# Causal attention block with norms, then routed expert feed-forward layers

A Trainium2 kernel in Tile, and a series of changes to it. Each change is traced through the code, then its result is given.

The first phase walks B * HP head pairs in one software-pipelined loop: TensorE makes queries, scores and attention products, VectorE reduces, ScalarE takes exponentials, the two share the normalising, and GpSimd masks the bias tiles and computes the inverse roots. Beside the pairs, the loop loads and normalises x tiles of later sequences and finishes the output projection, norms and router logits of the previous one. The second phase finds a threshold per expert by counting, gathers the chosen tokens, runs two matrix layers built from block sums, and adds the results into `out` by accumulating scatters. Data hazards on tiles and DRAM are ordered by semaphores that the framework generates, and slots are recycled when a tile's last access is done. The `Pinned` wrappers additionally keep each instruction issued through them behind the one written just before it on its engine, pinned or not, while a ready unpinned one may overtake.

## The inputs

The reference program's inputs, by name, type and shape:

~~~text
x: float32 [16, 512, 512]
fside_16xSxS_0: float32 [16, 512, 512]
cond_64: float32 [16, 64]
mask_BxS_bk0: bool [16, 512]
L0_cond_g_in: float32 [512]
L0_cond_null_attn_bias: float32 [16]
L0_cond_Wq: float32 [512, 1024]
L0_cond_Wkv: float32 [512, 128]
L0_cond_Wo: float32 [1024, 512]
L0_cond_g_out: float32 [512]
L0_ffn_norm_weight: float32 [512]
L0_ffn_router_weight: float32 [16, 512]
L0_ffn_router_bias: float32 [16]
L0_ffn_fc1_weight: float32 [16, 2048, 512]
L0_ffn_fc1_bias: float32 [16, 2048]
L0_ffn_fc2_weight: float32 [16, 512, 2048]
L0_ffn_fc2_bias: float32 [16, 512]
~~~

## The kernel

This version passes the check below. Parts that the changes do not touch are left out, as marked.

~~~python
from contextlib import ExitStack
import concourse.bass as bass
import concourse.tile as tile
from concourse import mybir
from concourse.masks import make_identity
from concourse._compat import with_exitstack
F32 = mybir.dt.float32
BF16 = mybir.dt.bfloat16
F16 = mybir.dt.float16
I32 = mybir.dt.int32
U8 = mybir.dt.uint8
AF = mybir.ActivationFunctionType
ALU = mybir.AluOpType
AX = mybir.AxisListType
PSUM = bass.MemoryType.PSUM
DRAM = bass.MemoryType.DRAM
P = 128
EPS = 1e-5
BIG = float(2.0**100)
@with_exitstack
def tile_adaln_ffn(
    ctx: ExitStack,
# ... lines 23 to 41 left out
):
    nc = tc.nc
    B, N, D = x.shape
    H = 2 * bias.shape[0]
    DH = null_kv.shape[1]
    E, _, F = fc1.shape
    NT = B * N
    TT = NT // P
    CAP = NT // E
    DC = D // P
    FC = F // P
    QB = N // P
    HP = H // 2
    NC = P // E
    CR = TT // NC
    G = CAP // P
# ... lines 58 to 61 left out
    SW = off[-1] + ext[-1]
    PB = 3 * (QB - 1) + QB
    toff = [sum(QB - k for k in range(kb)) for kb in range(QB)]
    TB = SW // P
    SQ = 32
    SN = P // SQ
    x_t = x.rearrange("b n d -> (b n) d")
    out_t = out.rearrange("b n d -> (b n) d")
    dram = ctx.enter_context(tc.tile_pool(name="dram", bufs=1, space=DRAM))
    table = dram.tile([NT, D], F32, name="table")
    gtab = dram.tile([NT, E], F32, name="gtab")
    ctab = dram.tile([E * TT, P], F32, name="ctab")
    causal = dram.tile([HP, P, 2, SW], F32, name="causal")
    keep = ctx.enter_context(tc.tile_pool(name="keep", bufs=1))
    ident = keep.tile([P, P], F32, name="ident")
    make_identity(nc, ident)
    lt = keep.tile([P, E, TT], F32, name="lt")
    ones = keep.tile([P, P], F32, name="ones")
    nc.vector.memset(ones, 1.0)
    same = keep.tile([P, P], F32, name="same")
    same_v = same.rearrange("p (e c) -> p e c", c=NC)
    nc.gpsimd.affine_select(
        out=same_v, in_=ones.rearrange("p (e c) -> p e c", c=NC), pattern=[[-NC, E], [0, NC]],
        compare_op=ALU.is_ge, fill=0.0, base=0, channel_multiplier=1,
    )
    nc.gpsimd.affine_select(
        out=same_v, in_=same_v, pattern=[[NC, E], [0, NC]],
        compare_op=ALU.is_ge, fill=0.0, base=NC - 1, channel_multiplier=-1,
    )
    ahead_of = keep.tile([P, P], F32, name="ahead_of")
    nc.gpsimd.affine_select(
        out=ahead_of, in_=same, pattern=[[1, P]], compare_op=ALU.is_ge, fill=0.0,
        base=-1, channel_multiplier=-1,
    )
    same16 = keep.tile([P, P], F16, name="same16")
    nc.vector.tensor_copy(same16, same)
    ahead16 = keep.tile([P, P], F16, name="ahead16")
    nc.vector.tensor_copy(ahead16, ahead_of)
    bits = keep.tile([P, 31], I32, name="bits")
    for k in range(31):
        nc.vector.memset(bits[:, k : k + 1], 1 << k)
    class Pinned:
        def __init__(self, engine):
            self.engine = engine
        def __getattr__(self, name):
            made = getattr(self.engine, name)
            def call(*args, **kwargs):
                self.last = tc.keep_in_program_order(made(*args, **kwargs))
                return self.last
            return call
    te, ve, se, ge, sy = [
        Pinned(a) for a in (nc.tensor, nc.vector, nc.scalar, nc.gpsimd, nc.sync)
    ]
    with ExitStack() as st:
        const = st.enter_context(tc.tile_pool(name="const", bufs=1))
        work = st.enter_context(tc.tile_pool(name="work", bufs=2))
        xnp = st.enter_context(tc.tile_pool(name="xnp", bufs=QB))
        small = st.enter_context(tc.tile_pool(name="small", bufs=4))
        seq = st.enter_context(tc.tile_pool(name="seq", bufs=2))
        biasp = st.enter_context(tc.tile_pool(name="biasp", bufs=2))
        probs = st.enter_context(tc.tile_pool(name="probs", bufs=2))
        probd = st.enter_context(tc.tile_pool(name="probd", bufs=1))
        probt = st.enter_context(tc.tile_pool(name="probt", bufs=2))
        qap = st.enter_context(tc.tile_pool(name="qap", bufs=2))
        outp = st.enter_context(tc.tile_pool(name="outp", bufs=2 * HP - 2))
        ps_s = st.enter_context(tc.tile_pool(name="ps_s", bufs=4, space=PSUM))
        ps_t = st.enter_context(tc.tile_pool(name="ps_t", bufs=1, space=PSUM))
        ps_m = st.enter_context(tc.tile_pool(name="ps_m", bufs=3, space=PSUM))
        wkv_c = wkv.rearrange("(c p) n -> p c n", p=P)
        wvk_sb = const.tile([P, DC, 2 * DH], F32, name="wvk_sb")
        g_in_sb = const.tile([P, DC], F32, name="g_in_sb")
        wq_sb = const.tile([P, DC, H * DH], F32, name="wq_sb")
        nb_sb = const.tile([P, H], F32, name="nb_sb")
        nn_sb = const.tile([P, H], F32, name="nn_sb")
        vk_col = const.tile([P, 1], F32, name="vk_col")
        nv_col = const.tile([P, 1], F32, name="nv_col")
        wo_sb = const.tile([P, HP, D], F32, name="wo_sb")
        g_out_sb = const.tile([P, D], F32, name="g_out_sb")
        nw_sb = const.tile([P, D], F32, name="nw_sb")
        rw_sb = const.tile([P, DC, E], F32, name="rw_sb")
        rb_sb = const.tile([P, E], F32, name="rb_sb")
        x0 = {}
        for t in range(QB):
            x0[t] = work.tile([P, D], F32, name=f"x_0_{t}", tag="x" if t < 2 else "xf")
            nc.sync.dma_start(out=x0[t], in_=x_t[t * P : (t + 1) * P, :])
        for j in range(2):
            nc.scalar.dma_start(
                out=wvk_sb[:, :, j * DH : (j + 1) * DH], in_=wkv_c[:, :, (1 - j) * DH : (2 - j) * DH]
            )
        nc.scalar.dma_start(out=g_in_sb, in_=g_in)
        wq_c = wq.rearrange("(c p) n -> p c n", p=P)
        for cols in (slice(0, 2 * P), slice(2 * P, H * DH)):
            nc.scalar.dma_start(out=wq_sb[:, :, cols], in_=wq_c[:, :, cols])
        for j in range(2):
            nc.gpsimd.dma_start(
                out=vk_col[j * DH : (j + 1) * DH, :],
                in_=null_kv[1 - j].rearrange("(d o) -> d o", o=1),
            )
        nc.gpsimd.dma_start(out=nb_sb, in_=null_bias.partition_broadcast(P))
        for j in range(2):
            nc.gpsimd.dma_start(
                out=nv_col[j * DH : (j + 1) * DH, :], in_=null_kv[1].rearrange("(d o) -> d o", o=1)
            )
        def later_weights():
            ge.dma_start(out=wo_sb, in_=wo.rearrange("(c p) n -> p c n", p=P))
            ge.dma_start(out=g_out_sb, in_=g_out.partition_broadcast(P))
            ge.dma_start(out=nw_sb, in_=norm_w.partition_broadcast(P))
            ge.dma_start(out=rw_sb, in_=router_w.rearrange("(c p) e -> p c e", p=P))
            ge.dma_start(out=rb_sb, in_=router_b.partition_broadcast(P))
        mhalf = const.tile([P, 1], F32, name="mhalf")
        nc.vector.memset(mhalf, -0.5)
        one_sb = const.tile([P, P], BF16, name="one_sb")
# ... lines 174 to 177 left out
        for i in range(2):
            km = const.tile([P, N], BF16, name=f"km{i}")
            nc.vector.memset(km, 0.0)
            kms.append(km)
        class Norm:
            def __init__(self, tag):
                self.tag = tag
            def column(self, name, n=1):
                return small.tile([P, n], F32, name=f"{self.tag}_{name}", tag=f"{self.tag}_{name}")
            def inv_sqrt(self, src, mul):
                t = self.column("t")
                ve.tensor_scalar(t, src, mul, EPS, ALU.mult, ALU.add)
                r = self.column("r")
                ge.tensor_tensor(r, t, mhalf, ALU.pow)
                return r
            def measure(self, src):
                self.src = src
                s6 = self.column("s6", nc.vector.BN_STATS_DIM)
                ve.bn_stats(s6, src)
                self.mv = self.column("mv", nc.vector.BN_AGGR_DIM)
                ve.bn_aggr(self.mv, s6)
                self.r = self.inv_sqrt(self.mv[:, 1:2], 1.0)
            def apply(self, dst):
                ve.tensor_scalar(dst, self.src, self.mv[:, 0:1], self.r, ALU.subtract, ALU.mult)
        def load_bias(p):
            bt = biasp.tile([P, 2, SW], F32, name=f"bias_{p}", tag="bias")
            sy.dma_start(out=bt, in_=causal[p % HP] if p >= HP else bias[p])
            return bt
        def mask_bias(p, bt):
            with tc.issue_after(ge.last.ins):
                for q in range(QB):
                    diag = bt[:, :, off[q] + ext[q] - P : off[q] + ext[q]]
                    ge.affine_select(
                        out=diag, in_=diag, pattern=[[0, 2], [-1, P]],
                        compare_op=ALU.is_ge, fill=-BIG, base=0, channel_multiplier=1,
                    )
            ge.dma_start(out=causal[p], in_=bt)
        class Sequence:
            def __init__(self, b):
                self.b = b
                self.xts, self.xns, self.ots, self.xfs, self.zs, self.zps = {}, {}, [], {}, {}, {}
            def load(self, t):
                b = self.b
                rows = slice(b * N + t * P, b * N + (t + 1) * P)
                xt = work.tile([P, D], F32, name=f"x_{b}_{t}", tag="x")
                sy.dma_start(out=xt, in_=x_t[rows, :])
                self.xts[t] = xt
            def turn(self, t):
                if t == 0:
                    self.xnt = seq.tile([P, DC, N], F32, name=f"xnt_{self.b}", tag="xnt")
                odd = self.b == 0 and t % 2 == 1
                pool, tag = (ps_m, "m") if odd else (ps_t, "t")
                tp = pool.tile([P, DC, P], F32, name=f"xtp_{self.b}_{t}", tag=tag)
                for c in range(DC):
                    te.transpose(tp[:, c, :], self.xns[t][:, c * P : (c + 1) * P], ident)
                dst = self.xnt[:, :, t * P : (t + 1) * P]
                if odd:
                    for c in range(DC):
                        se.activation(dst[:, c, :], tp[:, c, :], AF.Copy, scale=g_in_sb[:, c : c + 1])
                else:
                    ve.tensor_tensor(
                        dst, tp, g_in_sb.unsqueeze(2).to_broadcast([P, DC, P]), ALU.mult
                    )
            def mask(self):
                m8 = small.tile([DH + 1, N], U8, name=f"m8_{self.b}", tag="m8", bufs=1)
                self.km = kms[self.b % 2]
                for r in (0, DH):
                    nc.sync.dma_start(out=m8[r : r + 1, :], in_=mask[self.b : self.b + 1, :])
                for r in (0, DH):
                    ve.tensor_scalar(
                        self.km[r : r + 1, :], m8[r : r + 1, :], BIG, -BIG, ALU.mult, ALU.add
                    )
            def keys_values(self, i):
                if i == 0:
                    self.ka = seq.tile([P, N], F32, name=f"ka_{self.b}", tag="ka")
                    self.vt = seq.tile([DH, N], F32, name=f"vt_{self.b}", tag="vt")
                toks = slice(i * N // 2, (i + 1) * N // 2)
                kp = ps_m.tile([P, N // 2], F32, name=f"kp_{self.b}_{i}", tag="m")
                for c in range(DC):
                    te.matmul(
                        kp, wvk_sb[:, c, :], self.xnt[:, c, toks], start=(c == 0), stop=(c == DC - 1)
                    )
                se.activation(self.ka[DH:, toks], kp[DH:, :], AF.Identity, bias=vk_col[DH:, :])
                ve.tensor_scalar(self.vt[:, toks], kp[:DH, :], vk_col[:DH, :], None, ALU.add)
                nc.sync.dma_start(out=self.ka[:DH, toks], in_=self.ka[DH:, toks])
            def turn_values(self):
                tp = ps_t.tile([P, QB, DH], F32, name=f"vtp_{self.b}", tag="t")
                for t in range(QB):
                    te.transpose(tp[:, t, :], self.vt[:, t * P : (t + 1) * P], ident[:DH, :DH])
                self.vp = seq.tile([P, QB, DH], F32, name=f"vp_{self.b}", tag="vp")
                se.copy(self.vp, tp)
            def project(self, t, i):
                b = self.b
                if i == 0:
                    self.zs[t] = work.tile([P, D], F32, name=f"z_{b}_{t}", tag="z")
                cols = slice(i * D // 2, (i + 1) * D // 2)
                op = ps_m.tile([P, D // 2], F32, name=f"op_{b}_{t}_{i}", tag="m")
                for c in range(HP):
                    te.matmul(
                        op, self.ots[c][:, t * P : (t + 1) * P], wo_sb[:, c, cols],
                        start=(c == 0), stop=(c == HP - 1),
                    )
                    if c == HP // 2 - 1:
                        yield
                se.copy(self.zs[t][:, cols], op)
            def project_part(self, t, cs):
                b = self.b
                op = ps_m.tile([P, D], F32, name=f"opp_{b}_{t}_{cs[0]}", tag="m")
                for c in cs:
                    te.matmul(
                        op, self.ots[c][:, t * P : (t + 1) * P], wo_sb[:, c, :],
                        start=(c == cs[0]), stop=(c == cs[-1]),
                    )
                if cs[0] == 0:
                    self.zps[t] = xnp.tile([P, D], F32, name=f"zp_{b}_{t}", tag="xn")
                    se.copy(self.zps[t], op)
                else:
                    self.zs[t] = self.zps[t]
                    ve.tensor_tensor(self.zs[t], op, self.zps[t], ALU.add)
            def turn_router(self, t):
                b = self.b
                xf = self.xfs.pop(t)
                self.rp = ps_m.tile([P, DC, P], F32, name=f"xfp_{b}_{t}", tag="m")
                for c in range(DC):
                    te.transpose(self.rp[:, c, :], xf[:, c * P : (c + 1) * P], ident)
                self.xft = work.tile([P, DC, P], F32, name=f"xft_{b}_{t}", tag="xft")
                se.copy(self.xft, self.rp)
            def logits(self, t):
                lp = self.rp[:, 0, :E]
                for c in range(DC):
                    te.matmul(
                        lp, self.xft[:, c, :], rw_sb[:, c, :], start=(c == 0), stop=(c == DC - 1)
                    )
                ve.tensor_tensor(lt[:, :, self.b * QB + t], lp, rb_sb, ALU.add)
        class InNorm:
            def __init__(self, sq, t):
                self.sq, self.t, self.norm = sq, t, Norm("ln")
            def a(self):
                self.norm.measure(self.sq.xts.pop(self.t))
            def b(self):
                xn = xnp.tile([P, D], F32, name=f"xn_{self.sq.b}_{self.t}", tag="xn")
                self.norm.apply(xn)
                self.sq.xns[self.t] = xn
            def c(self):
                pass
            d = root = c
        class OutNorm:
            def __init__(self, sq, t):
                self.sq, self.t, self.norm = sq, t, Norm("lo")
            def a(self):
                self.z = self.sq.zs.pop(self.t)
                self.norm.measure(self.z)
            def b(self, tail=False):
                self.norm.apply(self.z)
                (ve if tail else ge).tensor_tensor(self.z, self.z, g_out_sb, ALU.mult)
            def c(self):
                sq, t = self.sq, self.t
                self.xf = work.tile([P, D], F32, name=f"xf_{sq.b}_{t}", tag="xf")
                self.ss = small.tile([P, 1], F32, name=f"ss_{sq.b}_{t}", tag="ss")
                se.activation(self.xf, self.z, AF.Square, accum_out=self.ss)
            def root(self):
                self.rr = Norm("rms").inv_sqrt(self.ss, 1.0 / D)
            def d(self):
                sq, t = self.sq, self.t
                ve.scalar_tensor_tensor(self.xf, self.z, self.rr, nw_sb, ALU.mult, ALU.mult)
                row = sq.b * N + t * P
                nc.sync.dma_start(out=table[row : row + P, :], in_=self.xf)
                sq.xfs[t] = self.xf
        class Pair:
            def __init__(self, sq, hp):
                self.sq, self.hp = sq, hp
                self.name = f"{sq.b}_{hp}"
                self.sps = {}
            def queries(self):
                qp = ps_m.tile([P, N], F32, name=f"qp_{self.name}", tag="m")
                for c in range(DC):
                    te.matmul(
                        qp, wq_sb[:, c, self.hp * P : (self.hp + 1) * P], self.sq.xnt[:, c, :],
                        start=(c == 0), stop=(c == DC - 1),
                    )
                    if c == DC // 2 - 1:
                        yield
                self.qa = qap.tile([P, N], F32, name=f"qa_{self.name}", tag="qa")
                se.activation(self.qa, qp, AF.Copy, scale=scale)
            def scores(self, *blocks):
                sq = self.sq
                sps = [
                    ps_s.tile([P, N], F32, name=f"sp_{self.name}_{j}_{blocks[0]}", tag="s")
                    for j in range(2)
                ]
                halves = [slice(j * DH, (j + 1) * DH) for j in range(2)]
                at = 0
                for q in blocks:
# ... lines 371 to 383 left out
            def reduce(self, q, bias_t):
                if q == QB - 1:
                    self.pt = probs.tile([P, 2, PB, P], F32, name=f"p_{self.name}", tag="p")
                    self.nm = small.tile([P, 2, QB], F32, name=f"nm_{self.name}", tag="nm")
                    self.sm = small.tile([P, 2, QB], F32, name=f"sm_{self.name}", tag="sm")
                def blocks(a):
                    return a.rearrange("p (k c) -> p k c", c=P)
                for j in range(2):
# ... lines 392 to 397 left out
                    )
            def row(self, j, q):
                return self.pt[:, j, q : q + 3 * q + 1 : 3, :]
            def exps(self, q):
                for j in range(2):
                    cols = self.row(j, q)
                    se.activation(
                        cols, cols, AF.Exp, bias=self.nm[:, j, q : q + 1], scale=-1.0,
                        accum_out=self.sm[:, j, q : q + 1],
                    )
            def sums(self):
                hp = self.hp
                ne = small.tile([P, 2, QB], F32, name=f"ne_{self.name}", tag="ne")
                ve.tensor_tensor(
                    ne, self.nm, nb_sb[:, 2 * hp : 2 * hp + 2].unsqueeze(2).to_broadcast([P, 2, QB]),
                    ALU.add,
                )
                se.activation(ne, ne, AF.Exp)
                ve.tensor_tensor(self.sm, self.sm, ne, ALU.add)
                self.rs = small.tile([P, 2, QB], F32, name=f"rs_{self.name}", tag="rs")
                ve.reciprocal(self.rs, self.sm)
            def normalize(self, *qs):
                for q in qs:
                    for j in range(2):
                        cols, r = self.row(j, q), self.rs[:, j, q : q + 1]
                        if q > 0:
                            se.activation(cols, cols, AF.Copy, scale=r)
                        else:
                            ve.tensor_scalar_mul(cols, cols, r)
            def turn(self):
                self.squares = probd.tile([P, SN, 2, TB, SQ], F32, name=f"sq_{self.name}", tag="sq")
                for at, to, n in ((0, 0, 7), (8, 7, 2), (12, 9, 1)):
                    for j in range(2):
                        ve.transpose(
                            self.squares[:, :, j, to : to + n, :].rearrange("p b n i -> p n b i"),
                            self.pt[:, j, at : at + n, :].rearrange("p n (b i) -> p n b i", i=SQ),
                        )
                self.ptt = probt.tile([P, SN, 2, TB, SQ], F32, name=f"pt_{self.name}", tag="pt")
            def move(self, engine, some):
                for i in some:
                    a, b = divmod(i, SN)
                    engine.dma_start(
                        out=self.ptt[b * SQ : (b + 1) * SQ, a],
                        in_=self.squares[a * SQ : (a + 1) * SQ, b],
                    )
            def turn_last(self):
                self.ptt = probt.tile([P, SN, 2, TB, SQ], F32, name=f"pt_{self.name}", tag="pt")
                for j in range(2):
                    for i, kbs in enumerate(((0,), (1,), (2, 3))):
                        todo = [(kb, q) for kb in kbs for q in range(kb, QB)]
                        pool, tag = ((ps_t, "t"), (ps_s, "s"))[i % 2]
                        tp = pool.tile([P, len(todo), P], F32, name=f"tp_{j}_{i}", tag=tag)
# ... lines 450 to 458 left out
            def attend(self):
                ap = ps_m.tile([P, N], F32, name=f"ap_{self.name}", tag="m")
                for kb in range(QB):
                    for j in range(2):
                        te.matmul(
                            ap[j * DH : (j + 1) * DH, kb * P :], self.sq.vp[:, kb, :],
                            self.ptt[:, :, j, toff[kb] : toff[kb] + QB - kb, :].rearrange(
                                "p a n i -> p n a i"
                            ),
                            start=(kb == 0), stop=(kb == QB - 1),
                        )
                ot = outp.tile([P, N], F32, name=f"ot_{self.name}", tag="ot")
                se.activation(ot, ap, AF.Identity, bias=nv_col)
                self.sq.ots.append(ot)
        def steps(*parts):
            for part in parts:
                if hasattr(part, "__next__"):
                    yield from part
                else:
                    part()
                yield
        def some(todo, n=None):
            while n is None or n > 0:
                if next(todo, todo) is todo:
                    return
                n = None if n is None else n - 1
# ... lines 485 to 488 left out
        for b in range(B):
            at = b * HP
            if b:
                beside = (
                    {1: (0,), 2: (1,), 3: (2,), 4: (3,), 5: (4, 5), 6: (6,), 7: (7,)} if b < end
                    else {1: (0, 1), 2: (2, 3), 3: (4, 5), 4: (6, 7)}
                )
                for k, hs in beside.items():
                    halves[at + k] = [(b - 1, h) for h in hs]
                for t, k in enumerate((3, 5, 6, 8) if b < end else (2, 3, 4, 5)):
                    norms[at + k] = (b - 1, t)
                for t, k in enumerate((4, 6, 7, 10) if b < end else (3, 4, 5, 6)):
                    routes[at + k] = (b - 1, t)
            if b + 1 <= end:
                ts, ks, v = ((0, 1, 2, 3), (2, 4), 5) if b else ((1, 2, 3, 4), (3, 5), 6)
                for t, k in enumerate(ts):
                    first.setdefault(at + k, []).append(lambda b=b, t=t: seqs[b + 1].turn(t))
                for i, k in enumerate(ks):
                    first.setdefault(at + k, []).append(lambda b=b, i=i: seqs[b + 1].keys_values(i))
                first.setdefault(at + v, []).append(lambda b=b: seqs[b + 1].turn_values())
                first.setdefault(at + 4, []).append(lambda b=b: seqs[b + 1].mask())
            if b + 2 <= end:
                for t, k in enumerate((1, 2, 4, 7) if b else (4, 5, 6, 7)):
                    ins[at + k] = [(b + 2, t)]
        ins[0], ins[1] = [(1, 0), (1, 1)], [(1, 2), (1, 3)]
        for p, tiles in ins.items():
            loads.setdefault(max(p - 2, min(p - 1, 0)), []).extend(tiles)
        seqs[0].xts = x0
        biases = {0: load_bias(0)}
        for pair in ((0, 1), (2, 3)):
            begun = [InNorm(seqs[0], t) for t in pair]
            for n in begun:
                n.a()
            for n in begun:
                n.b()
        mask_bias(0, biases[0])
        ve.tensor_scalar_mul(vk_col, vk_col, -1.0)
        for t in range(QB):
            seqs[0].turn(t)
        ve.tensor_scalar_mul(nn_sb, nb_sb, -1.0)
        seqs[0].mask()
        for i in range(2):
            seqs[0].keys_values(i)
        seqs[0].turn_values()
        ahead = Pair(seqs[0], 0)
        some(ahead.queries())
        for b, t in loads.get(-1, ()):
            seqs[b].load(t)
        now, behind, turned, late = None, None, None, ()
        for p in range(B * HP + 1):
            b, hp = divmod(p, HP)
            now, ahead = ahead, None
            if p + 1 < B * HP:
                biases[p + 1] = load_bias(p + 1)
                ahead = Pair(seqs[(p + 1) // HP], (p + 1) % HP)
            bt = biases.pop(p, None)
            chains = [InNorm(seqs[c], t) for c, t in ins.get(p, ())]
            if p in norms:
                chains.append(OutNorm(seqs[norms[p][0]], norms[p][1]))
            second = steps(*[seqs[c].project(*divmod(h, 2)) for c, h in halves.get(p, ())])
            asked = ahead.queries() if ahead else steps()
            if now:
                now.scores(3)
                now.scores(2, 0)
                now.reduce(3, bt)
                now.exps(3)
                now.reduce(2, bt)
                now.reduce(0, bt)
                now.exps(2)
                now.exps(0)
            for n in late:
                n.root()
            if now and behind:
                behind.turn()
                behind.move(sy, range(6, SN * SN))
                behind.move(ge, range(6))
            if p + 1 < HP:
                mask_bias(p + 1, biases[p + 1])
            if p == 1:
                later_weights()
            if 0 <= p - HP < NT // P:
                rows = slice((p - HP) * P, (p - HP + 1) * P)
                sy.dma_start(out=out_t[rows, :], in_=x_t[rows, :])
            for c, t in loads.get(p, ()):
                seqs[c].load(t)
# ... lines 574 to 576 left out
            if now:
                now.scores(1)
            else:
                behind.turn_last()
            some(asked)
            if now:
                now.reduce(1, bt)
                now.exps(1)
            some(second, 1)
            if p in routes:
                seqs[routes[p][0]].turn_router(routes[p][1])
            for n in chains:
                n.a()
# ... lines 590 to 595 left out
            if now:
                now.normalize(0)
                now.normalize(3)
            for part in first.get(p, ()):
                part()
            if now:
                now.normalize(2, 1)
            some(second, 2)
            if p in routes:
                seqs[routes[p][0]].logits(routes[p][1])
            some(second)
            for n in chains:
                n.c()
            late = chains
            for t in {HP - 2: (0,), HP - 1: (1,), HP: (2, 3)}.get(p - end * HP, ()):
                seqs[end].project_part(t, range(early))
            if not now:
                behind.attend()
            turned, behind = behind, now
        last = seqs[end]
        ve, se, ge, sy = nc.vector, nc.scalar, nc.gpsimd, nc.sync
        for t in range(QB):
            last.project_part(t, range(early, HP))
            n = OutNorm(last, t)
            n.a()
            n.b(tail=True)
            n.c()
            n.root()
            n.d()
        for t in range(QB):
            last.turn_router(t)
            last.logits(t)
    wp1 = ctx.enter_context(tc.tile_pool(name="wp1", bufs=4))
    wp2 = ctx.enter_context(tc.tile_pool(name="wp2", bufs=4))
    w2t = ctx.enter_context(tc.tile_pool(name="w2t", bufs=1))
    rt = ctx.enter_context(tc.tile_pool(name="rt", bufs=1))
    FQ = 4
    FW = F // 2 // FQ
    def weights(e):
        w1, w2 = [], []
        for i in range(FQ):
            w = wp1.tile([P, DC, 2, FW], F32, name=f"w1_{e}_{i}", tag="w1")
# ... lines 638 to 643 left out
        for i in range(FQ):
            w = wp2.tile([P, 2, FW // P, D], F32, name=f"w2_{e}_{i}", tag="w2")
# ... lines 646 to 652 left out
    blk = rt.tile([P, E, G], F32, name="blk")
    ridx = rt.tile([P, E, G], I32, name="ridx")
    slot = rt.tile([P, G], F32, name="slot")
    nc.gpsimd.iota(slot, pattern=[[P, G]], base=0, channel_multiplier=1,
                   allow_small_or_imprecise_dtypes=True)
    e64 = rt.tile([P, E, G], F32, name="e64")
    nc.gpsimd.iota(e64, pattern=[[TT, E], [0, G]], base=0, channel_multiplier=0,
                   allow_small_or_imprecise_dtypes=True)
    b1_sb = rt.tile([P, E, FC], F32, name="b1_sb")
    nc.sync.dma_start(out=b1_sb, in_=fc1_b.rearrange("p (e c) -> p e c", e=E))
    sel = w2t.tile([P, CR, P], F32, name="sel", tag="t2")
    gate = w2t.tile([P, E, TT], F32, name="gate", tag="t3")
    first = weights(0)
    xg_p = ctx.enter_context(tc.tile_pool(name="xg_p", bufs=1))
    sp = ctx.enter_context(tc.tile_pool(name="sp", bufs=2))
    hid = ctx.enter_context(tc.tile_pool(name="hid", bufs=FC // 2))
    yp = ctx.enter_context(tc.tile_pool(name="yp", bufs=3))
    te, ve, ge = [Pinned(a) for a in (nc.tensor, nc.vector, nc.gpsimd)]
    def find(e):
        cg = sp.tile([P, G, P], F32, name=f"cg_{e}", tag="cg", bufs=1)
        for g in range(G):
            ge.indirect_dma_start(
                out=cg[:, g, :], out_offset=None, in_=ctab[:, :],
                in_offset=bass.IndirectOffsetOnAxis(ap=ridx[:, e, g : g + 1], axis=0),
            )
        return cg
    def locate(e, cg):
        ve.tensor_tensor(cg, cg, slot.unsqueeze(2).to_broadcast([P, G, P]), ALU.is_le)
        wi = sp.tile([P, G], F32, name=f"wi_{e}", tag="wi")
        ve.tensor_reduce(wi, cg, AX.X, ALU.add)
        tok = sp.tile([P, G], I32, name=f"tok_{e}", tag="tok", bufs=3)
        ve.scalar_tensor_tensor(tok, blk[:, e, :], float(P), wi, ALU.mult, ALU.add)
        return tok
    def fetch(e, tok):
        xg = xg_p.tile([P, G, D], F32, name=f"xg_{e}", tag="xg")
        for g in range(G):
            ge.indirect_dma_start(
                out=xg[:, g, :], out_offset=None, in_=table[:, :],
                in_offset=bass.IndirectOffsetOnAxis(ap=tok[:, g : g + 1], axis=0),
            )
        return xg
    HC, HD, HT = FC // 2, DC // 2, CAP // 2
    def weight_sums(e, i, w):
        a = [[w[:, k * HD : (k + 1) * HD, h] for k in range(2)] for h in range(2)]
        t = wp1.tile([P, 3, HD, FW], F32, name=f"ws_{e}_{i}", tag="ws", bufs=3)
        s1, (s2, s3, s4) = a[1][0], [t[:, n] for n in range(3)]
        return (a, (s1, s2, s3, s4)), [
            lambda: ve.tensor_tensor(s3, a[0][0], a[1][0], ALU.subtract),
            lambda: ve.tensor_tensor(s1, a[1][0], a[1][1], ALU.add),
            lambda: ve.tensor_tensor(s2, s1, a[0][0], ALU.subtract),
            lambda: ve.tensor_tensor(s4, a[0][1], s2, ALU.subtract),
        ]
    def each(todo):
        for part in todo:
            part()
    with ExitStack() as st:
        big = st.enter_context(tc.tile_pool(name="big", bufs=1))
        sm = st.enter_context(tc.tile_pool(name="sm", bufs=2))
        ps_c = st.enter_context(tc.tile_pool(name="ps_c", bufs=2, space=PSUM))
        ps_w = st.enter_context(tc.tile_pool(name="ps_w", bufs=2, space=PSUM))
        CN = CR * P
        l2 = big.tile([P, CR, P], F32, name="l2")
        lt_v = lt.rearrange("p e (c r) -> p (e c) r", r=CR)
        for i in range(CR // 4):
            tp = ps_w.tile([P, 4, P], F32, name=f"ltp_{i}", tag="w")
# ... lines 718 to 724 left out
        def count(flags, than, op, red):
            nc.vector.tensor_scalar(flags, l2, than, None, op, ALU.add, accum_out=red)
        gt = sel.rearrange("p r i -> p (r i)")
        cand = None
        for k in range(31, -1, -1):
            red = sm.tile([P, 1], F16, name=f"red_{k}", tag="red")
            count(gt, 0.0 if cand is None else cand.bitcast(F32), ALU.is_ge, red)
            cnt = ps_c.tile([P, 1], F32, name=f"cnt_{k}", tag="cnt")
            nc.tensor.matmul(cnt, same16, red, start=True, stop=True)
            nxt = sm.tile([P, 1], I32, name=f"cand_{k}", tag="cand", bufs=3)
# ... lines 735 to 737 left out
            else:
                if k > 0:
                    up = sm.tile([P, 1], I32, name=f"up_{k}", tag="up")
# ... lines 741 to 743 left out
                back = sm.tile([P, 1], I32, name=f"back_{k}", tag="back")
# ... lines 745 to 750 left out
        eq = big.tile([P, CN], F32, name="eq")
        red2 = sm.tile([P, 2], F16, name="red2")
        count(gt, thr, ALU.is_gt, red2[:, 0:1])
        count(eq, thr, ALU.is_equal, red2[:, 1:2])
        offp = ps_c.tile([P, 3], F32, name="offp", tag="offp", bufs=1)
        nc.tensor.matmul(offp[:, 0:2], ahead16, red2, start=True, stop=True)
        nc.tensor.matmul(offp[:, 2:3], same16, red2[:, 0:1], start=True, stop=True)
        offs = sm.tile([P, 2], F32, name="offs")
        nc.vector.tensor_copy(offs, offp[:, 0:2])
        room = sm.tile([P, 1], F32, name="room")
# ... lines 761 to 764 left out
        s_eq = big.tile([P, CN], F32, name="s_eq")
        ve.tensor_tensor_scan(s_eq, one_v, eq, 0.0, ALU.mult, ALU.add)
        upto = big.tile([P, CR, P], F32, name="upto")
# ... lines 768 to 774 left out
        def tile_ends(es):
# ... lines 776 to 781 left out
            ends = ps_w.tile([P, n, TT], F32, name=f"ends_{es.start}", tag="w")
# ... lines 783 to 787 left out
        def slot_tiles(e, ends):
            flags = hid.tile([P, G, TT], F32, name=f"flags_{e}", tag="h")
            ve.tensor_tensor(
                flags, ends.unsqueeze(1).to_broadcast([P, G, TT]),
                slot.unsqueeze(2).to_broadcast([P, G, TT]), ALU.is_le,
            )
            ve.tensor_reduce(blk[:, e, :], flags, AX.X, ALU.add)
            ve.tensor_tensor(ridx[:, e, :], blk[:, e, :], e64[:, e, :], ALU.add)
# ... lines 796 to 798 left out
        for es in (slice(1, E // 2), slice(E // 2, E)):
            ends = tile_ends(es)
            kept = yp.tile([P, es.stop - es.start, TT], F32, name=f"kept_{es.start}", tag="y")
# ... lines 802 to 815 left out
    xe_p = ctx.enter_context(tc.tile_pool(name="xe_p", bufs=1))
    up = ctx.enter_context(tc.tile_pool(name="up", bufs=1))
    hsp = ctx.enter_context(tc.tile_pool(name="hsp", bufs=FC // 4))
    ps_x = ctx.enter_context(tc.tile_pool(name="ps_x", bufs=1, space=PSUM))
    ps_a = ctx.enter_context(tc.tile_pool(name="ps_a", bufs=2, space=PSUM))
    ps_r = ctx.enter_context(tc.tile_pool(name="ps_r", bufs=3, space=PSUM))
    def other_slot_tiles(i):
        es, kept = groups[i]
        for g in range(G):
            flags = sp.tile([P, es.stop - es.start, TT], F32, name=f"flags_{i}_{g}", tag="cg", bufs=1)
            ve.tensor_scalar(flags, kept, slot[:, g : g + 1], None, ALU.is_le)
            ve.tensor_reduce(blk[:, es, g], flags, AX.X, ALU.add)
        ve.tensor_tensor(ridx[:, es, :], blk[:, es, :], e64[:, es, :], ALU.add)
    def over_e(a):
        return a.unsqueeze(1).to_broadcast([P, E, TT])
    def shares():
        top = sp.tile([P, TT], F32, name="top", bufs=1)
# ... lines 833 to 837 left out
        for i in range(CR // 4):
            tp = ps_x.tile([P, 4, P], F32, name=f"selp_{i}", tag="x")
# ... lines 840 to 844 left out
        gs = sp.tile([P, TT], F32, name="gs", bufs=1)
        ve.tensor_reduce(gs, gate.rearrange("p e t -> p t e"), AX.X, ALU.add)
        none = sp.tile([P, TT], F32, name="none", bufs=1)
# ... lines 848 to 850 left out
        share = w2t.tile([P, TT, E], F32, name="share", tag="t4")
# ... lines 852 to 854 left out
    class Expert:
        def __init__(self, e, ws):
            self.e = e
            self.w1, self.w2 = ws
            self.sums, self.hs, self.hsums = {}, {}, {}
        def load_b2(self):
            self.b2 = sp.tile([P, D], F32, name=f"b2_{self.e}", tag="b2", bufs=1)
            nc.sync.dma_start(out=self.b2, in_=fc2_b[self.e].partition_broadcast(P))
        def turn(self, g):
            if g == 0:
                self.xe = xe_p.tile([P, DC, CAP], F32, name=f"xe_{self.e}", tag="xe")
            tp = ps_x.tile([P, DC, P], F32, name=f"xgp_{self.e}_{g}", tag="x")
            for c in range(DC):
                te.transpose(tp[:, c, :], self.xg[:, g, c * P : (c + 1) * P], ident)
            dst = self.xe[:, :, g * P : (g + 1) * P]
            if self.e == 0 and g % 2 == 1:
                nc.scalar.copy(dst, tp)
            else:
                ve.tensor_copy(dst, tp)
        def slot_sums(self):
            b = [[self.xe[:, i * HD : (i + 1) * HD, j * HT : (j + 1) * HT] for j in range(2)]
                 for i in range(2)]
            t = xe_p.tile([P, 3, HD, HT], F32, name=f"xt_{self.e}", tag="xt")
# ... lines 878 to 883 left out
        def weight_sums(self, i):
            self.sums[i], todo = weight_sums(self.e, i, self.w1[i])
            return todo
        def first_layer(self, m, beside):
# ... lines 888 to 890 left out
            def product(out, w, x, start=True):
                for r in range(2):
                    for c in range(HD):
                        te.matmul(
                            out[:, r, :], w[:, c, r * P : (r + 1) * P], x[:, c, :],
                            start=start and r == c == 0, stop=(c == HD - 1),
                            skip_group_check=not start or r > 0,
                        )
            def bank(pool, tag, of):
                return pool.tile([P, 2, HT], F32, name=f"{of}_{name}", tag=tag)
            def gelu(a, h, r):
                f = h * HC + 2 * m + r
                nc.scalar.activation(a[0], a[1], AF.Gelu, bias=b1_sb[:, self.e, f : f + 1])
# ... lines 904 to 907 left out
            u2 = up.tile([P, 2, HT], F32, name=f"u2_{name}", tag="u2")
# ... lines 909 to 914 left out
            u3 = up.tile([P, 2, HT], F32, name=f"u3_{name}", tag="u3")
            ve.tensor_tensor(u3, u2, pd, ALU.add)
            low, high = self.hs[m] = [
                hid.tile([P, 2, CAP], F32, name=f"h_{self.e}_{h}_{m}", tag="h") for h in range(2)
# ... lines 919 to 935 left out
        def hidden_sums(self, m):
            low, high = self.hs[m]
            a = [[h[:, :, j * HT : (j + 1) * HT] for h in (low, high)] for j in range(2)]
            t = hsp.tile([P, 3, 2, HT], F32, name=f"hs_{self.e}_{m}", tag="hs")
# ... lines 940 to 947 left out
        def second_sums(self, m):
            w = self.w2[m]
            b = [[w[:, h, :, j * D // 2 : (j + 1) * D // 2] for j in range(2)] for h in range(2)]
            if m == 0:
                self.t2 = [
                    w2t.tile([P, FQ, FW // P, D // 2], F32, name=f"w2t_{self.e}_{i}", tag=f"t{i}")
# ... lines 954 to 964 left out
        def second_layer(self, i, beside):
# ... lines 966 to 979 left out
            def bank(pool, tag):
                return pool.tile([P, D // 2], F32, name=f"{tag}_y_{name}_{done}", tag=tag)
            def finish(half, y):
                ve.tensor_tensor(y, y, self.b2, ALU.add)
                g = half * G // 2 + i
                nc.scalar.activation(y, y, AF.Copy, scale=self.gg[:, g, self.e : self.e + 1])
                ge.indirect_dma_start(
                    out=out_t,
                    out_offset=bass.IndirectOffsetOnAxis(ap=self.tok[:, g : g + 1], axis=0),
                    in_=y[:, :], in_offset=None, compute_op=ALU.add,
                )
# ... lines 991 to 994 left out
            u2 = up.tile([P, D // 2], F32, name=f"u2_y_{name}", tag="u2")
# ... lines 996 to 1000 left out
            u3 = up.tile([P, D // 2], F32, name=f"u3_y_{name}", tag="u3")
            ve.tensor_tensor(u3, u2, pd, ALU.add)
            y1 = yp.tile([P, D], F32, name=f"y1_{name}", tag="y")
# ... lines 1004 to 1009 left out
            y0 = yp.tile([P, D], F32, name=f"y0_{name}", tag="y")
# ... lines 1011 to 1022 left out
    def some_share():
        next(share)
    for e in range(E):
# ... lines 1026 to 1029 left out
        def place(n):
            if n < E:
                toks[n] = locate(n, cgs.pop(n))
        def next_tokens():
            if nxt:
                nxt.tok = toks.pop(e + 1)
                nxt.xg = fetch(e + 1, nxt.tok)
        def gates():
            now.gg = sp.tile([P, G, E], F32, name=f"gg_{e}", tag="gg")
            for g in range(G):
                ge.indirect_dma_start(
                    out=now.gg[:, g, :], out_offset=None, in_=gtab[:, :],
                    in_offset=bass.IndirectOffsetOnAxis(ap=now.tok[:, g : g + 1], axis=0),
                )
# ... lines 1044 to 1067 left out
        besides = [{}, {}]
        def beside(i, n, part, *args):
            besides[i].setdefault(n, []).append(lambda: part(*args))
        def find_late():
            if e + 2 < E:
                cgs[e + 2] = find(e + 2)
# ... lines 1074 to 1087 left out
def kernel(**inputs):
# ... lines 1089 to 1091 left out
    def a(name):
        return np.asarray(inputs[name])
    E, F, D = a("L0_ffn_fc1_weight").shape
# ... lines 1095 to 1120 left out
    for name, value in given:
        value = np.ascontiguousarray(value)
        arrays[f"in_{name}_dram"] = value
        args.append(
            nc.dram_tensor(
# ... lines 1126 to 1128 left out
    args.append(
        nc.dram_tensor("out_0_dram", a("x").shape, mybir.dt.float32, kind="ExternalOutput").ap()
# ... lines 1131 to 1136 left out
~~~

## The check

Each version is built for the chip and then run in the instruction-level simulator with its race detector on. The run must end, and the outputs must be finite and agree with the reference within bounds. A version can fail by a data race (a PSUM bank conflict among them), a semaphore race, a deadlock, NaN or inf, wrong values, a read of memory that it has not written, or a refusal by the build. The simulator fills memory that was never written with NaN and refuses most reads of bytes that still belong to an earlier tile. Tile gives a tile its slot at its first write; tiles of one tag take their slots in the order in which the code first writes them, while other ready work may be reordered; a deadlock over slots is found when the kernel is built.

## Change 1, to the kernel above

~~~diff
--- before.py
+++ after.py
@@ -220,7 +220,7 @@
                 b = self.b
                 rows = slice(b * N + t * P, b * N + (t + 1) * P)
                 xt = work.tile([P, D], F32, name=f"x_{b}_{t}", tag="x")
-                sy.dma_start(out=xt, in_=x_t[rows, :])
+                nc.sync.dma_start(out=xt, in_=x_t[rows, :])
                 self.xts[t] = xt
             def turn(self, t):
                 if t == 0:
@@ -512,7 +512,7 @@
                     ins[at + k] = [(b + 2, t)]
         ins[0], ins[1] = [(1, 0), (1, 1)], [(1, 2), (1, 3)]
         for p, tiles in ins.items():
-            loads.setdefault(max(p - 2, min(p - 1, 0)), []).extend(tiles)
+            loads.setdefault(max(p - 2, -1), []).extend(tiles)
         seqs[0].xts = x0
         biases = {0: load_bias(0)}
         for pair in ((0, 1), (2, 3)):
@@ -541,6 +541,8 @@
             if p + 1 < B * HP:
                 biases[p + 1] = load_bias(p + 1)
                 ahead = Pair(seqs[(p + 1) // HP], (p + 1) % HP)
+            for c, t in loads.get(p, ()):
+                seqs[c].load(t)
             bt = biases.pop(p, None)
             chains = [InNorm(seqs[c], t) for c, t in ins.get(p, ())]
             if p in norms:
~~~

The change puts `Sequence.load` on unpinned `nc.sync`, keys loads at `max(p - 2, -1)`, and adds a load loop at the top of each iteration while the existing one stays. Two things are to be checked: whether the four loads at key -1 can wait for "x" slots without blocking `load_bias(1)`, and whether repeated loads of a block fit the two "x" slots and leave `xts` valid.

`max(p - 2, -1)` is -1 for p = 0 and for p = 1, so x_1_0 to x_1_3 are all written before the loop. Tag "x" has two slots. x_1_0 and x_1_1 take them, and x_1_2 waits for `apply` in iteration 0's `InNorm` chain. `load_bias` still calls `sy.dma_start`, and `tc.keep_in_program_order` holds that DMA at its written place on the sync queue, behind the four loads, although these are plain `nc.sync`.

`apply` needs `self.r` from `ge.tensor_tensor(r, t, mhalf, ALU.pow)`. On pinned `ge`, `mask_bias(p + 1, biases[p + 1])` comes before it and needs bias_1. bias_1 has a free slot but stands behind x_1_2, which closes the circle. TensorE runs on until pair 1's `scores(3)` and `scores(2, 0)` hold all four "s" slots.

Repeated loads start at p = 2, for `ins[4]`. The unread copy frees its slot after its own DMA and `xts[t]` keeps the later tile, so they cost only traffic. The build deadlocks before them.

Verdict: it deadlocks.

Result: the version deadlocked.

~~~text
DeadlockException: Deadlock detected!
Tile x_1_2_324 (needed by I-325, InstDMACopy from kernel.py::223) is waiting for a slot of tag 'x' of pool 'work' (bufs=2); all of that tag's slots are held by x_1_0_320, x_1_1_322.
Tile m8_2_1965 (needed by I-1966, InstDMACopy from kernel.py::245) is waiting for a slot of tag 'm8' of pool 'small' (bufs=1); all of that tag's slots are held by m8_1_940.
Tile sp_0_1_0_1_503 (needed by I-505, InstMatmult from kernel.py::109) is waiting for a slot of tag 's' of pool 'ps_s' (bufs=4); all of that tag's slots are held by sp_0_1_0_2_433, sp_0_1_0_3_427, sp_0_1_1_2_434, sp_0_1_1_3_428.
If the tiles on a line above must be live at the same time, raise bufs= for their tag or give some of them another tag.
  line 1134, in kernel: with tile.TileContext(nc) as tc:
~~~

## Change 2, to the kernel above

~~~diff
--- before.py
+++ after.py
@@ -512,7 +512,7 @@
                     ins[at + k] = [(b + 2, t)]
         ins[0], ins[1] = [(1, 0), (1, 1)], [(1, 2), (1, 3)]
         for p, tiles in ins.items():
-            loads.setdefault(max(p - 2, min(p - 1, 0)), []).extend(tiles)
+            loads.setdefault(max(p - 2, -1), []).extend(tiles)
         seqs[0].xts = x0
         biases = {0: load_bias(0)}
         for pair in ((0, 1), (2, 3)):
@@ -541,6 +541,8 @@
             if p + 1 < B * HP:
                 biases[p + 1] = load_bias(p + 1)
                 ahead = Pair(seqs[(p + 1) // HP], (p + 1) % HP)
+            for c, t in loads.get(p, ()):
+                seqs[c].load(t)
             bt = biases.pop(p, None)
             chains = [InNorm(seqs[c], t) for c, t in ins.get(p, ())]
             if p in norms:
@@ -569,8 +571,6 @@
             if 0 <= p - HP < NT // P:
                 rows = slice((p - HP) * P, (p - HP + 1) * P)
                 sy.dma_start(out=out_t[rows, :], in_=x_t[rows, :])
-            for c, t in loads.get(p, ()):
-                seqs[c].load(t)
             for n in late:
                 n.d()
             some(asked, 1)
~~~

The change keys the x loads at `max(p - 2, -1)` and moves the load loop to the top of each iteration, leaving the loads on pinned `sy`. Two things are to be checked: whether the later loads on `sy` get "x" slots without needing the `behind.move` copies queued after them, and whether the four loads at key -1 get slots without needing `load_bias(1)` queued after them.

A load at the top of iteration p fetches the tile of `ins[p + 2]`. With two "x" slots it waits at most for the `InNorm` chain of iteration p. That chain reads x, VectorE statistics and a GpSimd pow; `behind.move(sy, range(6, SN * SN))` writes `ptt`, which `attend` reads. `behind.turn()` needs `squares` free, so it waits for the copies of iteration p - 1, whose preceding load was served by chain p - 1. The later loads hold.

Keys p = 0 and p = 1 both become -1, so x_1_0 to x_1_3 precede `load_bias(1)` on pinned `sy`. x_1_0 and x_1_1 fill both slots. x_1_2 needs `apply` of iteration 0, which needs the pow on `ge`. In `ge` order that pow follows `mask_bias(p + 1, biases[p + 1])`, whose `affine_select` needs bias_1. The DMA of bias_1 is queued behind x_1_2 on `sy`.

No member can move. TensorE goes on to pair 1, fills the four "s" slots with `scores(3)` and `scores(2, 0)`, and stops at `scores(1)`: a deadlock.

Verdict: it deadlocks.

Result: the version deadlocked.

~~~text
DeadlockException: Deadlock detected!
Tile m8_2_1951 (needed by I-1952, InstDMACopy from kernel.py::245) is waiting for a slot of tag 'm8' of pool 'small' (bufs=1); all of that tag's slots are held by m8_1_934.
Tile x_1_2_324 (needed by I-325, InstDMACopy from kernel.py::109) is waiting for a slot of tag 'x' of pool 'work' (bufs=2); all of that tag's slots are held by x_1_0_320, x_1_1_322.
Tile sp_0_1_0_1_503 (needed by I-505, InstMatmult from kernel.py::109) is waiting for a slot of tag 's' of pool 'ps_s' (bufs=4); all of that tag's slots are held by sp_0_1_0_2_433, sp_0_1_0_3_427, sp_0_1_1_2_434, sp_0_1_1_3_428.
If the tiles on a line above must be live at the same time, raise bufs= for their tag or give some of them another tag.
  line 1132, in kernel: with tile.TileContext(nc) as tc:
~~~

## Change 3, to the kernel above

~~~diff
--- before.py
+++ after.py
@@ -105,10 +105,7 @@
             self.engine = engine
         def __getattr__(self, name):
             made = getattr(self.engine, name)
-            def call(*args, **kwargs):
-                self.last = tc.keep_in_program_order(made(*args, **kwargs))
-                return self.last
-            return call
+            return lambda *args, **kwargs: tc.keep_in_program_order(made(*args, **kwargs))
     te, ve, se, ge, sy = [
         Pinned(a) for a in (nc.tensor, nc.vector, nc.scalar, nc.gpsimd, nc.sync)
     ]
@@ -201,16 +198,15 @@
                 ve.tensor_scalar(dst, self.src, self.mv[:, 0:1], self.r, ALU.subtract, ALU.mult)
         def load_bias(p):
             bt = biasp.tile([P, 2, SW], F32, name=f"bias_{p}", tag="bias")
-            sy.dma_start(out=bt, in_=causal[p % HP] if p >= HP else bias[p])
+            nc.sync.dma_start(out=bt, in_=causal[p % HP] if p >= HP else bias[p])
             return bt
         def mask_bias(p, bt):
-            with tc.issue_after(ge.last.ins):
-                for q in range(QB):
-                    diag = bt[:, :, off[q] + ext[q] - P : off[q] + ext[q]]
-                    ge.affine_select(
-                        out=diag, in_=diag, pattern=[[0, 2], [-1, P]],
-                        compare_op=ALU.is_ge, fill=-BIG, base=0, channel_multiplier=1,
-                    )
+            for q in range(QB):
+                diag = bt[:, :, off[q] + ext[q] - P : off[q] + ext[q]]
+                ge.affine_select(
+                    out=diag, in_=diag, pattern=[[0, 2], [-1, P]],
+                    compare_op=ALU.is_ge, fill=-BIG, base=0, channel_multiplier=1,
+                )
             ge.dma_start(out=causal[p], in_=bt)
         class Sequence:
             def __init__(self, b):
@@ -220,7 +216,7 @@
                 b = self.b
                 rows = slice(b * N + t * P, b * N + (t + 1) * P)
                 xt = work.tile([P, D], F32, name=f"x_{b}_{t}", tag="x")
-                sy.dma_start(out=xt, in_=x_t[rows, :])
+                nc.sync.dma_start(out=xt, in_=x_t[rows, :])
                 self.xts[t] = xt
             def turn(self, t):
                 if t == 0:
@@ -512,7 +508,7 @@
                     ins[at + k] = [(b + 2, t)]
         ins[0], ins[1] = [(1, 0), (1, 1)], [(1, 2), (1, 3)]
         for p, tiles in ins.items():
-            loads.setdefault(max(p - 2, min(p - 1, 0)), []).extend(tiles)
+            loads.setdefault(max(p - 2, -1), []).extend(tiles)
         seqs[0].xts = x0
         biases = {0: load_bias(0)}
         for pair in ((0, 1), (2, 3)):
@@ -541,6 +537,8 @@
             if p + 1 < B * HP:
                 biases[p + 1] = load_bias(p + 1)
                 ahead = Pair(seqs[(p + 1) // HP], (p + 1) % HP)
+            for c, t in loads.get(p, ()):
+                seqs[c].load(t)
             bt = biases.pop(p, None)
             chains = [InNorm(seqs[c], t) for c, t in ins.get(p, ())]
             if p in norms:
@@ -569,8 +567,6 @@
             if 0 <= p - HP < NT // P:
                 rows = slice((p - HP) * P, (p - HP + 1) * P)
                 sy.dma_start(out=out_t[rows, :], in_=x_t[rows, :])
-            for c, t in loads.get(p, ()):
-                seqs[c].load(t)
             for n in late:
                 n.d()
             some(asked, 1)
~~~

The change removes `Pinned.last` and the `issue_after` block, unpins the DMAs of `load_bias` and `load`, and issues x loads earlier, at the top of each iteration. Two things are to be checked: whether `load_bias` reads `causal[p % HP]` only after the store in `mask_bias` has landed, and whether the four loads at key -1 can wait for "x" slots while `bias_1` still arrives.

`causal` is a tile of the `dram` pool. `mask_bias(p, bt)` writes `causal[p]` for p = 0 to HP - 1, the last of them in iteration HP - 2. The first reader is `load_bias(HP)`, written in iteration HP - 1. The store and the load name the same DRAM tile, so the load carries a wait for the store's semaphore. Its full count means the data has landed, as the Trainium skill says under "DMA: Bandwidth & Descriptors". The queue position of the load adds nothing to that. The `affine_select` writes precede the store on pinned `ge`.

x_1_0 and x_1_1 fill the two "x" slots, so x_1_2 waits for `apply` in iteration 0. `load_bias(1)` is now plain `nc.sync`; `biasp` has a second slot free, and ready work may overtake a waiting load. bias_1 arrives, `mask_bias` of bias_1 runs, the pow behind it on `ge` gives `self.r`, and `apply` releases both slots. The next pinned `sy` work, the copies of `behind.move` at p = 1, then finds x_1_2 and x_1_3 served.

Verdict: it passes the check.

Result: the version passed the check.

## Change 4, on top of change 3

~~~diff
--- before.py
+++ after.py
@@ -106,9 +106,7 @@
         def __getattr__(self, name):
             made = getattr(self.engine, name)
             return lambda *args, **kwargs: tc.keep_in_program_order(made(*args, **kwargs))
-    te, ve, se, ge, sy = [
-        Pinned(a) for a in (nc.tensor, nc.vector, nc.scalar, nc.gpsimd, nc.sync)
-    ]
+    te, ve, se, ge = [Pinned(a) for a in (nc.tensor, nc.vector, nc.scalar, nc.gpsimd)]
     with ExitStack() as st:
         const = st.enter_context(tc.tile_pool(name="const", bufs=1))
         work = st.enter_context(tc.tile_pool(name="work", bufs=2))
@@ -207,7 +205,8 @@
                     out=diag, in_=diag, pattern=[[0, 2], [-1, P]],
                     compare_op=ALU.is_ge, fill=-BIG, base=0, channel_multiplier=1,
                 )
-            ge.dma_start(out=causal[p], in_=bt)
+            nc.sync.dma_start(out=causal[p], in_=bt)
+            return bt
         class Sequence:
             def __init__(self, b):
                 self.b = b
@@ -558,7 +557,7 @@
                 n.root()
             if now and behind:
                 behind.turn()
-                behind.move(sy, range(6, SN * SN))
+                behind.move(nc.sync, range(6, SN * SN))
                 behind.move(ge, range(6))
             if p + 1 < HP:
                 mask_bias(p + 1, biases[p + 1])
@@ -566,7 +565,7 @@
                 later_weights()
             if 0 <= p - HP < NT // P:
                 rows = slice((p - HP) * P, (p - HP + 1) * P)
-                sy.dma_start(out=out_t[rows, :], in_=x_t[rows, :])
+                nc.sync.dma_start(out=out_t[rows, :], in_=x_t[rows, :])
             for n in late:
                 n.d()
             some(asked, 1)
@@ -609,7 +608,7 @@
                 behind.attend()
             turned, behind = behind, now
         last = seqs[end]
-        ve, se, ge, sy = nc.vector, nc.scalar, nc.gpsimd, nc.sync
+        ve, se, ge = nc.vector, nc.scalar, nc.gpsimd
         for t in range(QB):
             last.project_part(t, range(early, HP))
             n = OutNorm(last, t)
~~~

The change drops the pinned `sy`, issues its remaining DMAs on plain `nc.sync`, and moves the `causal` store from `ge` to `nc.sync`, with `mask_bias` returning `bt`. Two things are to be checked: whether the unpinned copies from `squares` to `ptt` get slots and finish before `attend` reads them, and whether the `causal[p]` store follows all the `affine_select` writes and precedes the later `load_bias`.

`move` makes SN * SN = 16 copies per pair, ten on `nc.sync` and six on `ge`. Each reads `squares`, written by `ve.transpose`, and writes a part of `ptt`, read by the `te.matmul` of `attend`. The framework tracks both tiles, so every copy waits for the transposes and the matmuls wait for all sixteen copies, pinned or not. `squares` has one slot: the next pair's transposes wait for the sixteen reads. `ptt` has two, given out pair by pair. A copy on `nc.sync` needs nothing but `squares` and its `ptt` slot, and without the pin no waiting "x" load stands in front of it.

The store `nc.sync.dma_start(out=causal[p], in_=bt)` reads all of `bt`, including the QB diagonal blocks that `affine_select` rewrites, so it waits for all of them. `load_bias` reads `causal[p % HP]` from p = HP on; this is a read after that write on one DRAM tile and waits for the store's completion. The store is also an access of `bt`, so the bias slot is not reused under it. Both printed callers ignore the returned `bt`.

Verdict: it passes the check.

Result: the version passed the check.

## Change 5, on top of change 3

~~~diff
--- before.py
+++ after.py
@@ -217,23 +217,18 @@
                 rows = slice(b * N + t * P, b * N + (t + 1) * P)
                 xt = work.tile([P, D], F32, name=f"x_{b}_{t}", tag="x")
                 nc.sync.dma_start(out=xt, in_=x_t[rows, :])
+                nc.sync.dma_start(out=out_t[rows, :], in_=xt)
                 self.xts[t] = xt
             def turn(self, t):
                 if t == 0:
                     self.xnt = seq.tile([P, DC, N], F32, name=f"xnt_{self.b}", tag="xnt")
-                odd = self.b == 0 and t % 2 == 1
-                pool, tag = (ps_m, "m") if odd else (ps_t, "t")
-                tp = pool.tile([P, DC, P], F32, name=f"xtp_{self.b}_{t}", tag=tag)
+                tp = ps_t.tile([P, DC, P], F32, name=f"xtp_{self.b}_{t}", tag="t")
                 for c in range(DC):
                     te.transpose(tp[:, c, :], self.xns[t][:, c * P : (c + 1) * P], ident)
-                dst = self.xnt[:, :, t * P : (t + 1) * P]
-                if odd:
-                    for c in range(DC):
-                        se.activation(dst[:, c, :], tp[:, c, :], AF.Copy, scale=g_in_sb[:, c : c + 1])
-                else:
-                    ve.tensor_tensor(
-                        dst, tp, g_in_sb.unsqueeze(2).to_broadcast([P, DC, P]), ALU.mult
-                    )
+                ve.tensor_tensor(
+                    self.xnt[:, :, t * P : (t + 1) * P], tp,
+                    g_in_sb.unsqueeze(2).to_broadcast([P, DC, P]), ALU.mult,
+                )
             def mask(self):
                 m8 = small.tile([DH + 1, N], U8, name=f"m8_{self.b}", tag="m8", bufs=1)
                 self.km = kms[self.b % 2]
~~~

The change makes `load` also store `xt` to `out_t`, beside the existing copy from `x_t`, and sends every `Sequence.turn` through `ps_t` and VectorE. Two things are to be checked: whether both writes to each row of `out_t` land before the accumulating `indirect_dma_start` in `finish`, and whether the single "t" slot of `ps_t` can serve all turns in the pinned order.

`load` fills `xt` by one DMA and stores it to `out_t[rows, :]` by another, which waits for the first because it reads `xt`. The loop's copy writes the same rows from `x_t`, so both writers carry identical bytes. All name the same DRAM rows, hence the two writes are ordered, and the scatter with `compute_op=ALU.add` in `finish`, written after both, waits for their semaphores. Sequence 0 comes from `x0` and has the loop's copy alone. The new store is one more access of `xt`; besides `xt` it waits at most for the loop's copy of the same rows where that is written earlier, so the "x" slot is merely held until it completes.

A turn writes one tile of tag "t" by `DC` transposes on pinned `te`, and one multiply on pinned `ve` reads it. The transposes of the next turn wait for that multiply, which stands in `ve` order ahead of anything that needs them. `turn_values` shares the slot and `se.copy(self.vp, tp)` frees it. The pools keep 4 + 1 + 3 = 8 banks, and the multiply has one PSUM input, `tp`, beside `g_in_sb` in SBUF.

Verdict: it passes the check.

Result: the version passed the check.

## Change 6, on top of change 3

~~~diff
--- before.py
+++ after.py
@@ -140,7 +140,7 @@
         x0 = {}
         for t in range(QB):
             x0[t] = work.tile([P, D], F32, name=f"x_0_{t}", tag="x" if t < 2 else "xf")
-            nc.sync.dma_start(out=x0[t], in_=x_t[t * P : (t + 1) * P, :])
+            sy.dma_start(out=x0[t], in_=x_t[t * P : (t + 1) * P, :])
         for j in range(2):
             nc.scalar.dma_start(
                 out=wvk_sb[:, :, j * DH : (j + 1) * DH], in_=wkv_c[:, :, (1 - j) * DH : (2 - j) * DH]
@@ -216,7 +216,7 @@
                 b = self.b
                 rows = slice(b * N + t * P, b * N + (t + 1) * P)
                 xt = work.tile([P, D], F32, name=f"x_{b}_{t}", tag="x")
-                nc.sync.dma_start(out=xt, in_=x_t[rows, :])
+                sy.dma_start(out=xt, in_=x_t[rows, :])
                 self.xts[t] = xt
             def turn(self, t):
                 if t == 0:
@@ -238,7 +238,7 @@
                 m8 = small.tile([DH + 1, N], U8, name=f"m8_{self.b}", tag="m8", bufs=1)
                 self.km = kms[self.b % 2]
                 for r in (0, DH):
-                    nc.sync.dma_start(out=m8[r : r + 1, :], in_=mask[self.b : self.b + 1, :])
+                    sy.dma_start(out=m8[r : r + 1, :], in_=mask[self.b : self.b + 1, :])
                 for r in (0, DH):
                     ve.tensor_scalar(
                         self.km[r : r + 1, :], m8[r : r + 1, :], BIG, -BIG, ALU.mult, ALU.add
@@ -255,7 +255,7 @@
                     )
                 se.activation(self.ka[DH:, toks], kp[DH:, :], AF.Identity, bias=vk_col[DH:, :])
                 ve.tensor_scalar(self.vt[:, toks], kp[:DH, :], vk_col[:DH, :], None, ALU.add)
-                nc.sync.dma_start(out=self.ka[:DH, toks], in_=self.ka[DH:, toks])
+                sy.dma_start(out=self.ka[:DH, toks], in_=self.ka[DH:, toks])
             def turn_values(self):
                 tp = ps_t.tile([P, QB, DH], F32, name=f"vtp_{self.b}", tag="t")
                 for t in range(QB):
@@ -337,7 +337,7 @@
                 sq, t = self.sq, self.t
                 ve.scalar_tensor_tensor(self.xf, self.z, self.rr, nw_sb, ALU.mult, ALU.mult)
                 row = sq.b * N + t * P
-                nc.sync.dma_start(out=table[row : row + P, :], in_=self.xf)
+                sy.dma_start(out=table[row : row + P, :], in_=self.xf)
                 sq.xfs[t] = self.xf
         class Pair:
             def __init__(self, sq, hp):
~~~

The change pins the x, mask, `ka` and `table` DMAs to program order on `sy`, leaving `load_bias` on unpinned `nc.sync`. Two things are to be checked: whether the key -1 loads, waiting on `sy` for "x" slots, hold back nothing that the `InNorm` freeing those slots needs, and whether later loads on `sy` can always issue before the `behind.move` and `ka` copies queued after them.

On `sy` the key -1 loads follow the x0, mask and `ka` DMAs of sequence 0. x_1_0 and x_1_1 take the two "x" slots and x_1_2 waits for `apply` in iteration 0. That needs the pow on `ge`, written after `mask_bias(p + 1, biases[p + 1])`, which needs bias_1. `load_bias` uses plain `nc.sync`, so bias_1 may overtake the waiting load, and `biasp` has a free slot for it. The pow runs, `apply` releases both slots, and x_1_2 and x_1_3 issue. The next work on `sy`, the `behind.move` copies, comes only at p = 1.

Later, a load written at the top of iteration p is for `ins[p + 2]`; two slots make it wait at most for chain p. The DMAs behind it write `ptt`, read by `attend`, `ka`, read as keys of the next sequence, `m8`, `table` and `out_t`; the chain reads none of these. `behind.turn()` of iteration p needs `squares` free, hence the copies of p - 1. These stand behind a load that chain p - 1 served, so every wait points back.

Verdict: it passes the check.

Result: the version passed the check.

## Change 7, on top of change 4

~~~diff
--- before.py
+++ after.py
@@ -205,8 +205,7 @@
                     out=diag, in_=diag, pattern=[[0, 2], [-1, P]],
                     compare_op=ALU.is_ge, fill=-BIG, base=0, channel_multiplier=1,
                 )
-            nc.sync.dma_start(out=causal[p], in_=bt)
-            return bt
+            ge.dma_start(out=causal[p], in_=bt)
         class Sequence:
             def __init__(self, b):
                 self.b = b
~~~

The change moves the `causal` store in `mask_bias` from unpinned `nc.sync` to pinned `ge` and drops the returned `bt`. Two things are to be checked: whether the store can issue at its place in the `ge` order without waiting on later `ge` work, and whether `load_bias` for `p >= HP`, on unpinned `nc.sync`, reads `causal[p % HP]` only after that store has landed.

In `mask_bias` the QB `ge.affine_select` calls and then `ge.dma_start(out=causal[p], in_=bt)` stand in pinned order. The store reads `bt`, so it waits for the bias load and for those selects, all written before it. Its target `causal[p]` has no reader until `load_bias` reaches p = HP. Later `ge` work, such as the pow of the `InNorm` chain, stands behind the store and is not an input to it. The bias load is plain `nc.sync` with two slots, so no waiting x load holds it back. The store can issue at its place.

Program order alone would not finish the selects: the Trainium skill, "GPSIMD Engine Reference", says consecutive Pool instructions are no barrier. Here the framework's dependency on `bt` supplies the wait. Likewise `load_bias` names `causal[p % HP]`, a part of the DRAM tile that the store wrote earlier in the program, so its DMA waits for the store's completion semaphore although the two sit on different queues. Both calls of `mask_bias` ignored the returned `bt`.

Verdict: it passes the check.

Result: the version passed the check.

## Change 8, on top of change 6

~~~diff
--- before.py
+++ after.py
@@ -198,7 +198,7 @@
                 ve.tensor_scalar(dst, self.src, self.mv[:, 0:1], self.r, ALU.subtract, ALU.mult)
         def load_bias(p):
             bt = biasp.tile([P, 2, SW], F32, name=f"bias_{p}", tag="bias")
-            nc.sync.dma_start(out=bt, in_=causal[p % HP] if p >= HP else bias[p])
+            sy.dma_start(out=bt, in_=causal[p % HP] if p >= HP else bias[p])
             return bt
         def mask_bias(p, bt):
             for q in range(QB):
@@ -238,7 +238,7 @@
                 m8 = small.tile([DH + 1, N], U8, name=f"m8_{self.b}", tag="m8", bufs=1)
                 self.km = kms[self.b % 2]
                 for r in (0, DH):
-                    sy.dma_start(out=m8[r : r + 1, :], in_=mask[self.b : self.b + 1, :])
+                    nc.sync.dma_start(out=m8[r : r + 1, :], in_=mask[self.b : self.b + 1, :])
                 for r in (0, DH):
                     ve.tensor_scalar(
                         self.km[r : r + 1, :], m8[r : r + 1, :], BIG, -BIG, ALU.mult, ALU.add
~~~

The change pins the `load_bias` DMA to program order on `sy` and returns the two `m8` loads in `mask` to unpinned `nc.sync`. Two things are to be checked: whether the `m8` rows land before VectorE builds `km` from them, and whether the key -1 loads on `sy` can get "x" slots without needing the `bias_1` load queued after them.

The two `nc.sync.dma_start(out=m8[r : r + 1, :], in_=mask[self.b : self.b + 1, :])` calls write `m8`, and `ve.tensor_scalar` reads the same rows into `self.km`. That read after write on a tracked tile makes VectorE wait for each DMA, whatever the queue order. The single "m8" slot passes to the next sequence after those reads. This place holds.

`load_bias` is now on `sy`, like `load`. Before the loop `sy` holds the four loads of key -1; the first thing it gets in iteration 0 is `load_bias(1)`. x_1_0 and x_1_1 occupy both "x" slots, so x_1_2 waits for `apply` in iteration 0. `apply` waits for `self.r`, a pow on pinned `ge`. That pow stands after `mask_bias(p + 1, biases[p + 1])`, whose `affine_select` waits for bias_1. bias_1 owns a free slot, yet its DMA is behind x_1_2 on `sy`.

The circle is closed. TensorE advances to pair 1, where `scores(3)` and `scores(2, 0)` take the four "s" slots and `scores(1)` finds none. The build deadlocks.

Verdict: it deadlocks.

Result: the version deadlocked.

~~~text
DeadlockException: Deadlock detected!
Tile m8_2_1951 (needed by I-1952, InstDMACopy from kernel.py::241) is waiting for a slot of tag 'm8' of pool 'small' (bufs=1); all of that tag's slots are held by m8_1_934.
Tile x_1_2_324 (needed by I-325, InstDMACopy from kernel.py::108) is waiting for a slot of tag 'x' of pool 'work' (bufs=2); all of that tag's slots are held by x_1_0_320, x_1_1_322.
Tile sp_0_1_0_1_503 (needed by I-505, InstMatmult from kernel.py::108) is waiting for a slot of tag 's' of pool 'ps_s' (bufs=4); all of that tag's slots are held by sp_0_1_0_2_433, sp_0_1_0_3_427, sp_0_1_1_2_434, sp_0_1_1_3_428.
If the tiles on a line above must be live at the same time, raise bufs= for their tag or give some of them another tag.
  line 1128, in kernel: with tile.TileContext(nc) as tc:
~~~

## Change 9, on top of change 3

~~~diff
--- before.py
+++ after.py
@@ -509,8 +509,12 @@
         ins[0], ins[1] = [(1, 0), (1, 1)], [(1, 2), (1, 3)]
         for p, tiles in ins.items():
             loads.setdefault(max(p - 2, -1), []).extend(tiles)
-        seqs[0].xts = x0
+        for t in range(QB):
+            seqs[0].load(t)
         biases = {0: load_bias(0)}
+        ve.tensor_scalar_mul(vk_col, vk_col, -1.0)
+        ve.tensor_scalar_mul(nn_sb, nb_sb, -1.0)
+        seqs[0].mask()
         for pair in ((0, 1), (2, 3)):
             begun = [InNorm(seqs[0], t) for t in pair]
             for n in begun:
~~~

The change replaces the `x0` assignment with four `seqs[0].load` calls and adds the `vk_col`, `nn_sb` and `mask` steps before the first norms, with the later steps and the `x0` DMAs kept. Two things are to be checked: whether the four loads get "x" slots alongside the `x0` tiles, and whether `vk_col` holds the intended sign when `keys_values` reads it.

The `x0` tiles are still loaded, two under "x" and two under "xf", but `xts` no longer points to them. Their only access is their DMA, so each slot frees when it lands. `seqs[0].load(0)` and `load(1)` take the two "x" slots; tiles 2 and 3 wait until the first pair's `n.b()` has applied. `load_bias` is unpinned, so nothing is held up. The slots suffice.

`ve.tensor_scalar_mul(vk_col, vk_col, -1.0)` works in place, and it now stands twice: before the norms and after `mask_bias(0, biases[0])`. VectorE runs both in order, so `vk_col` is multiplied by (-1) * (-1) = 1 and again holds the null key and value as loaded. The repeated `nn_sb` and `mask` steps rewrite the same values from unchanged inputs.

`keys_values` adds `vk_col` to `kp`, so keys become k + null key and values v + null value, where the differences are meant. `attend` adds `nv_col` on top, which restores the null value only when it was subtracted. Every sequence reads this column, so the attention output is wrong.

Verdict: it gives wrong values.

Result: the version gave wrong values.

~~~text
output 0 (16, 512, 512): relative error 1.825e-01 (under 2e-2 is asked for); farthest at (3, 507, 1): -1.1871309280395508 for 1.731079339981079
~~~
